# A change to a kernel

A Trainium2 kernel in raw Bass. Each change is traced through the code before it is run; then its result is given, and at the end why.

## The inputs

From the reference program:

~~~python
kernel_name = 'mk_adj_preln_d2_adj_r2_410171'
_drawn_inputs = setup_inputs
def setup_inputs(seed: int=0):
    np.random.seed(seed)
    _w = jnp.asarray
    def _rec_inputs():
        import jax
        import jax.numpy as jnp
        _gk = jax.random.key(seed)
        x = -0.0003929 + 0.9999 * jax.random.normal(jax.random.fold_in(_gk, 1), (8, 1024, 256), jnp.float32)
        _a = jax.random.bernoulli(jax.random.fold_in(_gk, 2), 0.00195312, (8, 1024, 1024))
        _a = jnp.logical_or(_a, jnp.swapaxes(_a, -1, -2))
        _a = jnp.logical_or(_a, jnp.eye(1024, dtype=bool))
        _af = _a.astype(jnp.float32)
        _af = _af * jax.random.uniform(jax.random.fold_in(_gk, 3), (8, 1024, 1024), jnp.float32, 0.05, 1)
        adj = _af
        return (x, adj)
    x, adj = _rec_inputs()
    def _L0_gnn_setup():
        import jax, jax.numpy as jnp
        import numpy as np
        B, N, C_IN, C_OUT = (8, 2048, 256, 256)
        key = jax.random.key(seed)
        k1, k2, k3, k4 = jax.random.split(key, 4)
        node_features = jax.random.normal(k1, (B, N, C_IN), dtype=jnp.float32)
        adj_matrix = jax.random.uniform(k2, (B, N, N), dtype=jnp.float32)
        W = jax.random.normal(k3, (C_IN, C_OUT), dtype=jnp.float32) / np.sqrt(C_IN)
        b = jax.random.normal(k4, (C_OUT,), dtype=jnp.float32) * 0.01
        return {'node_features': node_features, 'adj_matrix': adj_matrix, 'W': W, 'b': b}
    _L0_gnn_all = _L0_gnn_setup()
    _L0_gnn_in = {k: v for k, v in _L0_gnn_all.items() if k in ('W', 'b')}
    del _L0_gnn_all
    def _L1_gnn_setup():
        import jax, jax.numpy as jnp
        import numpy as np
        B, N, D = (8, 1024, 256)
        key = jax.random.key(seed)
        ks = jax.random.split(key, 8)
        scale = 0.5 / np.sqrt(D)
        x = jax.random.normal(ks[0], (B, N, D), dtype=jnp.float32)
        adj = jax.random.uniform(ks[1], (B, N, N), dtype=jnp.float32)
        Wq_w = jax.random.normal(ks[2], (D, D), dtype=jnp.float32) * scale
        Wk_w = jax.random.normal(ks[3], (D, D), dtype=jnp.float32) * scale
        Wv_w = jax.random.normal(ks[4], (D, D), dtype=jnp.float32) * scale
        Wq_b = jnp.zeros((D,), dtype=jnp.float32)
        Wk_b = jnp.zeros((D,), dtype=jnp.float32)
        Wv_b = jnp.zeros((D,), dtype=jnp.float32)
        return {'x': x, 'adj': adj, 'Wq_w': Wq_w, 'Wq_b': Wq_b, 'Wk_w': Wk_w, 'Wk_b': Wk_b, 'Wv_w': Wv_w, 'Wv_b': Wv_b}
    _L1_gnn_all = _L1_gnn_setup()
    _L1_gnn_in = {k: v for k, v in _L1_gnn_all.items() if k in ('Wq_w', 'Wq_b', 'Wk_w', 'Wk_b', 'Wv_w', 'Wv_b')}
    del _L1_gnn_all
    return {'x': x, 'adj': adj, 'L0_gnn_W': _L0_gnn_in['W'], 'L0_gnn_b': _L0_gnn_in['b'], 'L1_gnn_Wq_w': _L1_gnn_in['Wq_w'], 'L1_gnn_Wq_b': _L1_gnn_in['Wq_b'], 'L1_gnn_Wk_w': _L1_gnn_in['Wk_w'], 'L1_gnn_Wk_b': _L1_gnn_in['Wk_b'], 'L1_gnn_Wv_w': _L1_gnn_in['Wv_w'], 'L1_gnn_Wv_b': _L1_gnn_in['Wv_b']}
def setup_inputs(seed=0):
    import zlib
    import numpy as np
    out = dict(_drawn_inputs(seed))
    spreads = {'L1_gnn_Wq_b': (0.0, 0.1), 'L1_gnn_Wk_b': (0.0, 0.8), 'L1_gnn_Wv_b': (0.0, 0.1)}
    factors = {'L0_gnn_b': 6.888}
    for name, (base, spread) in spreads.items():
        noise = np.random.default_rng([zlib.crc32(name.encode()), seed]).standard_normal(out[name].shape)
        drawn = base * np.exp(spread * noise) if base else spread * noise
        out[name] = jnp.asarray(drawn.astype(out[name].dtype))
    for name, factor in factors.items():
        out[name] = (out[name] * factor).astype(out[name].dtype)
    return out
~~~

## The kernel

This version passes the check below. Parts that the changes do not touch are left out, as marked.

~~~python
import concourse.bass as bass
from concourse import mybir
from contextlib import ExitStack
F32 = mybir.dt.float32
F32R = mybir.dt.float32r
ALU = mybir.AluOpType
ACT = mybir.ActivationFunctionType
P = 128
EPS = 1e-5
AHEAD, LEAD = 4, 2
RING = 16 + AHEAD
HALVES = 6
SIDE = {(6, 1): ("y", 1, 0), (6, 3): ("y", 1, 1), (8, 1): ("h", 1, 0), (8, 3): ("h", 1, 1),
        (9, 3): ("v", 1, 0), (10, 3): ("v", 1, 1), (11, 2): ("z", 1, 0), (12, 1): ("z", 1, 1),
        (12, 3): ("v", 1, 2), (13, 2): ("v", 1, 3), (14, 1): ("y", 1, 2), (14, 3): ("y", 1, 3),
        (0, 2): ("h", 0, 2), (1, 1): ("h", 0, 3), (1, 3): ("z", 0, 2), (2, 2): ("z", 0, 3),
        (3, 1): ("v", 0, 4), (4, 1): ("v", 0, 5), (4, 3): ("v", 0, 6), (5, 2): ("v", 0, 7)}
SUMS = {1: [(1, 1)], 3: [(1, 2)], 4: [(1, 3)], 6: [(1, 4), (1, 5)], 8: [(1, 6)], 10: [(1, 7)], 14: [(2, 0)]}
H0 = {9: (2, 0), 10: (2, 1), 11: (2, 2), 12: (2, 3), 14: (2, 4), 0: (1, 5), 2: (1, 6), 3: (1, 7)}
XB = {11: (2, 0), 13: (2, 1), 1: (1, 2), 5: (1, 3)}
X1B = {8: (1, 0), 9: (1, 1), 0: (0, 2), 2: (0, 3)}
STATS = {3: (0, 2), 4: (2, 4), 8: (4, 6), 10: (6, 8)}
def build(nc, x, adj, w0, b0, wq, bq, wk, bk, wv, bv, out):
    B, N, C = x.shape
    CH = C // P
    Q = 512
    NC = N // Q
    KT = N // P
    QT = Q // P
    TILES = NC * KT
    VW = C + 2
    assert (CH, NC, KT, QT, TILES) == (2, 2, 8, 4, 16)
    G, R, W = 4, 32, Q // 4
    adj_v = adj.rearrange("b (c q k r) (h g w) -> b c h g r (q k) w", c=NC, q=G, k=QT, r=R, h=NC, g=G)
    nat_v = adj.rearrange("b (c g k r) m -> b c k g r m", c=NC, g=G, k=QT, r=R)
    x_v = x.rearrange("b (c g k r) d -> b c g r k d", c=NC, g=G, k=QT, r=R)
    out_v = out.rearrange("b (c g k r) d -> b c g r k d", c=NC, g=G, k=QT, r=R)
    LOAD = 16 * G
    with ExitStack() as ctx:
        def sb(name, shape, dt=F32):
            return ctx.enter_context(nc.sbuf_tensor(name, shape, dt))
        def ps(name, shape):
            return ctx.enter_context(nc.psum_tensor(name, shape, F32))
        def sem(name):
            return ctx.enter_context(nc.semaphore(name))
        rows = sb("rows", [P, 2, G * QT, W])
        nat = sb("nat", [P, 2, N])
        a_t = sb("a_t", [P, RING, Q])
        hi = sb("hi", [P, 4, Q], F32R)
        lo = sb("lo", [P, 4, Q], F32R)
# ... lines 51 to 56 left out
        rsum = sb("rsum", [P, KT])
        rinv0 = sb("rinv0", [P, QT])
# ... lines 59 to 77 left out
        nm1 = sb("nm1", [P, 2, 2])
        rstd1 = sb("rstd1", [P, 2, 2])
        nmr1 = sb("nmr1", [P, 2, 2])
        pad = sb("pad", [P, 1])
        ident = sb("ident", [P, P])
        ones = sb("ones", [P, P])
        ones_r = sb("ones_r", [P, P], F32R)
        sums = sb("sums", [P, Q])
        mhalf = sb("mhalf", [P, QT])
        w_hi = sb("w_hi", [P, CH, C], F32R)
        w_lo = sb("w_lo", [P, CH, C], F32R)
        m_hi = sb("m_hi", [P, CH, C], F32R)
        m_lo = sb("m_lo", [P, CH, C], F32R)
        wv_hi = sb("wv_hi", [P, CH, VW], F32R)
# ... lines 92 to 94 left out
        bqk = sb("bqk", [P, 2, CH])
# ... lines 96 to 98 left out
        w_f = xs[:, 16:18, :]
        wq_f = xs[:, 18:20, :]
        wk_f = xs[:, 20:22, :]
        wv_f = xs[:, 22:24, :]
        bank_t = ps("bank_t", [P, Q])
        bank_s = ps("bank_s", [P, Q])
        agg = ps("agg", [P, CH, Q])
        att = ps("att", [P, QT, Q])
        rows_in = [sem(f"rows_in{h}") for h in range(2)]
        nat_in = [sem(f"nat_in{u}") for u in range(2)]
        x_got = [sem(f"x_got{c}") for c in range(NC)]
        weights_in = sem("weights_in")
        biases_in = sem("biases_in")
        stored = sem("stored")
        ident_zero = sem("ident_zero")
        ident_ready = sem("ident_ready")
        ones_ready = sem("ones_ready")
        sums_done = sem("sums_done")
        sums_ready = sem("sums_ready")
        sums_turned = sem("sums_turned")
        bprod_ready = sem("bprod_ready")
        setup_pe = sem("setup_pe")
        setup_dve = sem("setup_dve")
        w_ready = sem("w_ready")
        weights_ready = sem("weights_ready")
        ah_done = sem("ah_done")
# ... lines 125 to 133 left out
        rsum_ready = sem("rsum_ready")
# ... lines 135 to 146 left out
        rinv0_ready = sem("rinv0_ready")
        ht_lo_ready = sem("ht_lo_ready")
        z_lo_ready = sem("z_lo_ready")
# ... lines 150 to 168 left out
        def nth(per, batch, n, by=1):
            return max((batch * per + n + 1) * by, 0)
        def x_tile(a, r):
            return (2 * a + r // QT) % HALVES * QT + r % QT
        def side_at(b, t, pos):
            if (t, pos) not in SIDE:
                return None
            kind, later, n = SIDE[(t, pos)]
            return (kind, b + later, n) if b + later < B else None
        def weight_buf(b, t):
            return t % 4 if b == B - 1 else t % 2
        def adj_buf(n):
            return n % 4 if n < TILES else 2 + n % 2
        def score_bank(b, t):
            return (bank_s[:, :], agg[:, 0], agg[:, 1])[t % 3] if b == B - 1 else bank_s[:, :]
        def side_bank(kind, n, x):
            if n > 0 or x >= (2 if kind in ("h", "z") else QT):
                return bank_t[:, :]
            return {"y": (bank_s[:, :], bank_t[:, :], att[:, 0], att[:, 1]),
                    "h": (bank_s[:, :], bank_t[:, :]),
                    "z": (att[:, 0], att[:, 1]),
                    "v": (att[:, 2], att[:, 3], bank_s[:, :], bank_t[:, :])}[kind][x]
        block = ctx.enter_context(nc.Block())
        @block.sync
        def _(sp):
            def load_rows(chunk):
                a, c, h = chunk // 4, chunk // 2 % 2, chunk % 2
                if chunk > 1:
                    sp.wait_ge(a_t_ready, 4 * (chunk - 1))
                for g in (0, 2, 1, 3):
                    sp.dma_start(rows[R * g:R * g + R, h], adj_v[a, c, h, g]).then_inc(rows_in[h], 16)
            def load_nat(a, k):
                unit = KT * a + k - QT
                if unit > 1:
                    sp.wait_ge(rsum_ready, unit - 1)
                for g in (0, 2, 1, 3):
                    sp.dma_start(nat[R * g:R * g + R, unit % 2],
                                 nat_v[a, k // QT, k % QT, g]).then_inc(nat_in[unit % 2], 16)
            def load_x(a, c):
                s = x_tile(a, QT * c)
                if 2 * a + c >= HALVES:
                    sp.wait_ge(stored, (2 * a + c - HALVES + 1) * LOAD)
                elif a == 2:
                    sp.wait_ge(setup_pe, 1)
                    sp.wait_ge(w_ready, 1)
                for g in (0, 2, 1, 3):
                    sp.dma_start(xs[R * g:R * g + R, s:s + QT], x_v[a, c, g]).then_inc(x_got[c], 16)
            def store(a, c):
                s = x_tile(a, QT * c)
                sp.wait_ge(out_ready, nth(NC, a, c, QT))
                for g in (0, 2, 1, 3):
                    sp.dma_start(out_v[a, c, g], xs[R * g:R * g + R, s:s + QT]).then_inc(stored, 16)
            for g in range(2):
                sp.dma_start(xs[R * g:R * g + R, 0:QT], x_v[0, 0, g]).then_inc(x_got[0], 16)
            for g in range(2):
                sp.dma_start(rows[R * g:R * g + R, 0], adj_v[0, 0, 0, g]).then_inc(rows_in[0], 16)
            for g in range(2):
                sp.dma_start(xs[R * g:R * g + R, QT:2 * QT], x_v[0, 1, g]).then_inc(x_got[1], 16)
            for g in range(2):
                sp.dma_start(rows[R * g:R * g + R, 1], adj_v[0, 0, 1, g]).then_inc(rows_in[1], 16)
            sp.dma_start(b0_all[:, :], b0.rearrange("(a d) -> a d", a=1)
                         .to_broadcast([P, C])).then_inc(biases_in, 16)
            sp.dma_start(bv_all[:, :], bv.rearrange("(a d) -> a d", a=1)
                         .to_broadcast([P, C])).then_inc(biases_in, 16)
            with nc.allow_non_contiguous_dma(reason="two vectors of 256 down the partitions"):
                sp.dma_start(bqk[:, 0], bq.rearrange("(t p) -> p t", p=P)).then_inc(biases_in, 16)
                sp.dma_start(bqk[:, 1], bk.rearrange("(t p) -> p t", p=P)).then_inc(biases_in, 16)
            for dst, src in ((w_f, w0), (wq_f, wq), (wk_f, wk), (wv_f, wv)):
                sp.dma_start(dst, src.rearrange("(t p) d -> p t d", p=P)).then_inc(weights_in, 16)
            load_rows(2)
            load_rows(3)
            load_nat(0, 4)
            load_nat(0, 5)
            load_x(1, 0)
            load_rows(4)
            load_x(1, 1)
            load_nat(0, 6)
            load_nat(0, 7)
            load_rows(5)
            load_nat(1, 0)
            load_nat(1, 1)
            load_rows(6)
            load_nat(1, 2)
# ... lines 252 to 268 left out
            for part in range(2):
                sp.wait_ge(out_ready, nth(NC, B - 1, 0, QT) + 2 * part + 2)
                for g in range(2):
                    sp.dma_start(out_v[B - 1, 1, g][:, 2 * part:2 * part + 2],
                                 xs[R * g:R * g + R, s + 2 * part:s + 2 * part + 2]).then_inc(stored, 16)
            sp.wait_ge(stored, nth(NC, B - 1, 0, LOAD) + 2 * LOAD)
        @block.gpsimd
        def _(pool):
            def rstd_x(a, c):
                pool.wait_ge(st0_ready, nth(NC, a, c))
                pool.wait_ge(h0_hi_ready, nth(KT, a - 1, QT * c + QT - 1))
                pool.tensor_tensor(rstd0[:, c], ve0[:, c], mhalf[:, 0:QT], ALU.pow).then_inc(pow0, 1)
                pool.wait_ge(pow0, nth(NC, a, c))
                pool.tensor_tensor(nmr0[:, c], nm0[:, c], rstd0[:, c], ALU.mult).then_inc(ln0_ready, 1)
            def rstd_x1(a, n):
                pool.wait_ge(st1_ready, nth(4, a, n))
                pool.tensor_tensor(rstd1[:, n % 2], ve1[:, n % 2], mhalf[:, 0:2],
                                   ALU.pow).then_inc(pow1, 1)
                pool.wait_ge(pow1, nth(4, a, n))
                pool.tensor_tensor(nmr1[:, n % 2], nm1[:, n % 2], rstd1[:, n % 2],
                                   ALU.mult).then_inc(ln1_ready, 1)
            def adj_lo(n):
                pool.wait_ge(a_hi_ready, n + 1)
                pool.tensor_tensor(lo[:, adj_buf(n)], a_t[:, n % RING], hi[:, adj_buf(n)],
                                   ALU.subtract).then_inc(a_lo_ready, 1)
            def add_b0(a, pair):
                s = x_tile(a, 2 * pair)
                pool.wait_ge(biases_in, 4 * 16)
                pool.wait_ge(h0_ready, nth(KT, a, 2 * pair + 1))
                pool.tensor_tensor(xs[:, s:s + 2], xs[:, s:s + 2],
                                   b0_all[:, None, :].to_broadcast([P, 2, C]),
                                   ALU.add).then_inc(xb_ready, 1)
            def add_bv(a, pair):
                s = x_tile(a, 2 * pair)
                pool.wait_ge(h1_ready, nth(KT, a, 2 * pair + 1))
                pool.tensor_tensor(xs[:, s:s + 2], xs[:, s:s + 2],
                                   bv_all[:, None, :].to_broadcast([P, 2, C]),
                                   ALU.add).then_inc(x1b_ready, 1)
            pool.memset(ident[:, :], 0.0).then_inc(ident_zero, 1)
            pool.memset(mhalf[:, :], -0.5)
            pool.wait_ge(ident_zero, 1)
            pool.affine_select(out=ident[:, :], in_=ident[:, :], compare_op=ALU.not_equal,
                               fill=1.0, base=0, pattern=[[-1, P]],
                               channel_multiplier=1).then_inc(ident_ready, 1)
            pool.wait_ge(ident_ready, 1)
            rstd_x(0, 0)
            adj_lo(0)
# ... lines 316 to 344 left out
            for b in range(B):
                for t in range(TILES):
                    if t in (7, 15) and b + 1 < B:
                        rstd_x1(b + 1, 1 if t == 7 else 3)
                    w = weight_buf(b, t)
                    pool.wait_ge(p_hi_ready, nth(TILES, b, t))
                    pool.tensor_tensor(lo[:, w], pf[:, t % 2], hi[:, w],
                                       ALU.subtract).then_inc(p_lo_ready, 1)
# ... lines 353 to 364 left out
        def _(act):
            def h0_relu(a, r):
                c, s = r // QT, x_tile(a, r)
                act.wait_ge(ln0_ready, nth(NC, a, c))
                act.wait_ge(h0_ready, nth(KT, a, r - 2))
                act.activation(hf[:, r % 2], xs[:, s], ACT.Relu,
                               bias=nmr0[:, c, r % QT:r % QT + 1],
                               scale=rstd0[:, c, r % QT:r % QT + 1]).then_inc(hf_ready, 1)
                act.wait_ge(ah_done, nth(TILES, a - 1, KT + r))
                act.activation(h0_hi[:, r], xs[:, s], ACT.Relu,
                               bias=nmr0[:, c, r % QT:r % QT + 1],
                               scale=rstd0[:, c, r % QT:r % QT + 1]).then_inc(h0_hi_ready, 1)
            def row_sums(a, k):
                unit = KT * a + k - QT
                act.wait_ge(nat_in[unit % 2], (unit // 2 + 1) * LOAD)
                act.wait_ge(rinv0_ready, nth(NC, a - 1, k // QT))
                act.activation(nat[:, unit % 2], nat[:, unit % 2], ACT.Copy,
                               accum_out=rsum[:, k:k + 1]).then_inc(rsum_ready, 1)
            def adj_hi(n):
                act.wait_ge(a_t_ready, n + 1)
                act.wait_ge(ah_done, max(n - 3, 0) if n < TILES else n - 1)
                act.activation(hi[:, adj_buf(n)], a_t[:, n % RING], ACT.Copy).then_inc(a_hi_ready, 1)
            def g_split(a, c):
                act.wait_ge(ah_done, nth(TILES, a, KT * c + KT - 1))
                for k in range(CH):
                    act.activation(g_hi[:, k], agg[:, k], ACT.Copy).then_inc(g_hi_ready, 1)
            def h1_relu(a, n):
                act.wait_ge(ln1_ready, nth(4, a, n))
                if n % 2 == 0:
                    act.wait_ge(ht_done, nth(4, a, n - 1))
                for k in range(2):
                    act.activation(h1[:, 2 * (n % 2) + k], xs[:, x_tile(a, 2 * n + k)], ACT.Relu,
                                   bias=nmr1[:, n % 2, k:k + 1],
                                   scale=rstd1[:, n % 2, k:k + 1]).then_inc(h1_ready, 1)
            def side_hi(side):
                if side is None or side[0] == "y":
                    return
                kind, a, n = side
                bank = side_bank(*side)
                cols = slice(Q * (n // 2), Q * (n // 2) + Q)
                if kind == "h":
                    act.wait_ge(ht_done, nth(4, a, n))
                    act.activation(ht_hi[:, n % 2, cols], bank, ACT.Copy).then_inc(ht_hi_ready, 1)
                elif kind == "z":
                    act.wait_ge(z_done, nth(4, a, n))
                    act.activation(z_hi[:, n % 2, cols], bank, ACT.Identity,
                                   bias=bz[:, n % 2:n % 2 + 1]).then_inc(z_hi_ready, 1)
                else:
                    act.wait_ge(v_done, nth(KT, a, n))
                    act.activation(v_hi[:, n, 0:C], bank[:, 0:C], ACT.Copy).then_inc(v_hi_ready, 1)
            for g in range(2, G):
                act.dma_start(xs[R * g:R * g + R, 0:QT], x_v[0, 0, g]).then_inc(x_got[0], 16)
            for g in range(2, G):
                act.dma_start(rows[R * g:R * g + R, 0], adj_v[0, 0, 0, g]).then_inc(rows_in[0], 16)
            for g in range(2, G):
                act.dma_start(xs[R * g:R * g + R, QT:2 * QT], x_v[0, 1, g]).then_inc(x_got[1], 16)
            for g in range(2, G):
                act.dma_start(rows[R * g:R * g + R, 1], adj_v[0, 0, 1, g]).then_inc(rows_in[1], 16)
            for n in range(KT):
                h0_relu(0, n)
                adj_hi(n)
            adj_hi(8)
            adj_hi(9)
            g_split(0, 0)
            act.wait_ge(sums_done, 1)
            act.activation(sums[:, :], bank_s[:, :], ACT.Copy).then_inc(sums_ready, 1)
            adj_hi(10)
            adj_hi(11)
            row_sums(0, 4)
            row_sums(0, 5)
            h1_relu(0, 0)
            adj_hi(12)
            adj_hi(13)
            h1_relu(0, 1)
            adj_hi(14)
            side_hi(("h", 0, 0))
            side_hi(("h", 0, 1))
            adj_hi(15)
            row_sums(0, 6)
            row_sums(0, 7)
            h0_relu(1, 0)
            side_hi(("z", 0, 0))
            side_hi(("z", 0, 1))
            h0_relu(1, 1)
            adj_hi(16)
            g_split(0, 1)
            for r in range(QT):
                side_hi(("v", 0, r))
            adj_hi(17)
            h0_relu(1, 2)
            h0_relu(1, 3)
            h1_relu(0, 2)
            h1_relu(0, 3)
# ... lines 458 to 461 left out
            for b in range(B):
                for t in range(TILES):
# ... lines 464 to 475 left out
                    act.wait_ge(p_ready, nth(TILES, b, t))
                    act.activation(hi[:, w], pf[:, t % 2], ACT.Copy).then_inc(p_hi_ready, 1)
                    n = TILES * (b + 1) + t + AHEAD
                    if n < TILES * B:
# ... lines 480 to 495 left out
        def _(dve):
            def h0_split(a, r):
                dve.wait_ge(hf_ready, nth(KT, a, r))
                dve.wait_ge(h0_hi_ready, nth(KT, a, r))
                dve.tensor_tensor(h0_lo[:, r], hf[:, r % 2], h0_hi[:, r],
                                  ALU.subtract).then_inc(h0_ready, 1)
            def stats_x(a, r0, r1):
                dve.wait_ge(x_got[r0 // QT], nth(1, a, 0, LOAD))
                for r in range(r0, r1):
                    dve.bn_stats(st0[:, r % QT], xs[:, x_tile(a, r)]).then_inc(bn0, 1)
                if r1 % QT:
                    return
                c = r0 // QT
                dve.wait_ge(bn0, nth(KT, a, r1 - 1))
                dve.memset(pad[:, :], 0.0)
                for r in range(QT):
                    dve.bn_aggr(mv0[:, c, r], st0[:, r]).then_inc(mv0_ready, 1)
                dve.wait_ge(ln0_ready, nth(NC, a - 1, c))
                dve.wait_ge(mv0_ready, nth(KT, a, QT * c + QT - 1))
                dve.tensor_scalar(ve0[:, c], mv0[:, c, :, 1], EPS, None, ALU.add)
                dve.tensor_scalar(nm0[:, c], mv0[:, c, :, 0], -1.0, None, ALU.mult).then_inc(st0_ready, 1)
            def transpose_tile(n):
                if n % QT == 0:
                    dve.wait_ge(rows_in[n // QT % 2], (n // QT // 2 + 1) * LOAD)
                cols = slice(R * (n % QT), R * (n % QT) + R)
                dve.transpose(a_t[:, n % RING].rearrange("p (k q r) -> p k q r", k=QT, q=G),
                              rows[:, n // QT % 2, :, cols].rearrange("p (q k) r -> p k q r", q=G),
                              ).then_inc(a_t_ready, 1)
            def g_rest(a, c):
                for k in range(CH):
                    dve.wait_ge(g_hi_ready, nth(4, a, 2 * c + k))
                    dve.tensor_tensor(g_lo[:, k], agg[:, k], g_hi[:, k],
                                      ALU.subtract).then_inc(g_lo_ready, 1)
            def invert_sums(a, c):
                if a > 0 or c > 0:
                    dve.wait_ge(rsum_ready, nth(KT, a, QT * c + QT - 1 - QT))
                    dve.reciprocal(rinv0[:, :], rsum[:, QT * c:QT * c + QT]).then_inc(rinv0_ready, 1)
                else:
                    dve.wait_ge(sums_turned, 1)
                    dve.reciprocal(rinv0[:, :], bank_t[:, 0:QT]).then_inc(rinv0_ready, 1)
            def layer0_end(a, n):
                bank = side_bank("y", a, n)
                dve.wait_ge(y_done, nth(4, a, n))
                dve.wait_ge(rinv0_ready, nth(NC, a, n // 2))
                dve.wait_ge(xb_ready, nth(4, a, n))
                for k in range(2):
                    r = 2 * n + k
                    s = x_tile(a, r)
                    ins = dve.scalar_tensor_tensor(xs[:, s], bank[:, C * k:C * k + C],
                                                   rinv0[:, r % QT:r % QT + 1], xs[:, s],
                                                   ALU.mult, ALU.add)
                ins.then_inc(x1_ready, 1)
                dve.wait_ge(x1_ready, nth(4, a, n))
                for k in range(2):
                    dve.bn_stats(st1[:, k], xs[:, x_tile(a, 2 * n + k)]).then_inc(bn1, 1)
                dve.wait_ge(bn1, nth(KT, a, 2 * n + 1))
                dve.memset(pad[:, :], 0.0)
                for k in range(2):
                    dve.bn_aggr(mv1[:, n % 2, k], st1[:, k]).then_inc(mv1_ready, 1)
                dve.wait_ge(mv1_ready, nth(KT, a, 2 * n + 1))
                dve.tensor_scalar(ve1[:, n % 2], mv1[:, n % 2, :, 1], EPS, None, ALU.add)
                dve.tensor_scalar(nm1[:, n % 2], mv1[:, n % 2, :, 0], -1.0, None,
                                  ALU.mult).then_inc(st1_ready, 1)
            def side_lo(side):
# ... lines 560 to 570 left out
                elif kind == "z":
                    dve.wait_ge(z_hi_ready, nth(4, a, n))
                    dve.scalar_tensor_tensor(z_lo[:, n % 2, cols], bank, bz[:, n % 2:n % 2 + 1],
                                             z_hi[:, n % 2, cols], ALU.add,
                                             ALU.subtract).then_inc(z_lo_ready, 1)
                else:
                    dve.wait_ge(v_hi_ready, nth(KT, a, n))
# ... lines 578 to 581 left out
            def output(a, c):
                dve.wait_ge(pv_done, nth(TILES, a, KT * c + KT - 1))
                dve.wait_ge(x1b_ready, nth(4, a, 2 * c + 1))
                dve.reciprocal(rinv1[:, :], att[:, :, C]).then_inc(rinv1_ready, 1)
                dve.wait_ge(rinv1_ready, nth(NC, a, c))
                for r in range(QT):
                    s = x_tile(a, QT * c + r)
                    dve.scalar_tensor_tensor(xs[:, s], att[:, r, 0:C], rinv1[:, r:r + 1],
                                             xs[:, s], ALU.mult, ALU.add).then_inc(out_ready, 1)
            def output_last():
                a, c = B - 1, NC - 1
                dve.wait_ge(x1b_ready, nth(4, a, 3))
                for r in range(QT):
                    s = x_tile(a, QT * c + r)
                    dve.wait_ge(last_row, r + 1)
                    dve.reciprocal(rinv1[:, r:r + 1], att[:, r, C:C + 1]).then_inc(rinv1_ready, 1)
                    dve.wait_ge(rinv1_ready, nth(NC, a, c - 1) + r + 1)
                    dve.scalar_tensor_tensor(xs[:, s], att[:, r, 0:C], rinv1[:, r:r + 1],
                                             xs[:, s], ALU.mult, ALU.add).then_inc(out_ready, 1)
            links = [0]
            def link(ins):
                links[0] += 1
                ins.then_inc(setup_dve, 1)
                dve.wait_ge(setup_dve, links[0])
            def split_w():
                dve.wait_ge(biases_in, 4 * 16)
                dve.wait_ge(weights_in, 4 * 16)
                dve.tensor_tensor(bprod[:, :], bqk[:, 0], bqk[:, 1], ALU.mult).then_inc(bprod_ready, 1)
                link(dve.tensor_copy(w_hi[:, :, :], w_f))
                dve.tensor_tensor(w_lo[:, :, :], w_f, w_hi[:, :, :], ALU.subtract).then_inc(w_ready, 1)
            def split_products(k):
                dve.wait_ge(setup_pe, 1)
                dve.tensor_copy(m_hi[:, k], att[:, k, 0:C])
                link(dve.tensor_copy(wv_hi[:, k, 0:C + 1], att[:, CH + k, 0:C + 1]))
                dve.tensor_tensor(m_lo[:, k], att[:, k, 0:C], m_hi[:, k], ALU.subtract)
                dve.tensor_tensor(wv_lo[:, k, 0:C + 1], att[:, CH + k, 0:C + 1],
                                  wv_hi[:, k, 0:C + 1], ALU.subtract)
                if k:
                    link(dve.tensor_copy(bz[:, :], att[:, 0, C:C + CH]))
                    dve.tensor_copy(s0[:, :], att[:, 0, C + CH:C + CH + 1]).then_inc(weights_ready, 1)
                    dve.wait_ge(weights_ready, 1)
            dve.memset(ones[:, :], 1.0)
            dve.memset(ones_r[:, :].bitcast(F32), 1.0).then_inc(ones_ready, 1)
            dve.memset(v_hi[:, :, C:VW].bitcast(F32), 1.0)
            dve.memset(wv_hi[:, :, C + 1:VW].bitcast(F32), 0.0)
            dve.memset(wv_lo[:, :, C + 1:VW].bitcast(F32), 0.0)
            stats_x(0, 0, 4)
            transpose_tile(0)
            transpose_tile(1)
            h0_split(0, 0)
            transpose_tile(2)
            stats_x(0, 4, 8)
            h0_split(0, 1)
            for r in range(2, 7):
                transpose_tile(r + 1)
                h0_split(0, r)
            h0_split(0, 7)
            split_w()
            transpose_tile(8)
            transpose_tile(9)
            g_rest(0, 0)
            transpose_tile(10)
            transpose_tile(11)
            split_products(0)
            invert_sums(0, 0)
            layer0_end(0, 0)
            transpose_tile(12)
            layer0_end(0, 1)
            split_products(1)
            transpose_tile(13)
            stats_x(1, 0, 4)
            transpose_tile(14)
            side_lo(("h", 0, 0))
            side_lo(("h", 0, 1))
            transpose_tile(15)
# ... lines 657 to 701 left out
        def _(pe):
            def three(dst, l_hi, l_lo, r_hi, r_lo, start, stop):
                n = r_lo.shape[-1]
                pe.matmul(dst, l_hi, r_hi, start=start, stop=False)
                pe.matmul(dst[:, 0:n], l_hi, r_lo, start=False, stop=False)
                return pe.matmul(dst, l_lo, r_hi, start=False, stop=stop)
            def weight_products():
                pe.wait_ge(bprod_ready, 1)
                pe.wait_ge(biases_in, 4 * 16)
                pe.wait_ge(weights_in, 4 * 16)
                for k in range(CH):
                    ch = slice(P * k, P * k + P)
                    for o in range(CH):
                        pe.matmul(att[:, k, 0:C], wk_f[:, o, ch], wq_f[:, o, :],
                                  start=(o == 0), stop=(o == CH - 1))
                    for o in range(CH):
                        pe.transpose(att[:, CH + k, P * o:P * o + P], wv_f[:, o, ch], ident[:, :])
                    for o in range(CH):
                        pe.matmul(att[:, CH + k, C:C + 1], wk_f[:, o, ch], bqk[:, 0, o:o + 1],
                                  start=(o == 0), stop=(o == CH - 1))
                for k in range(CH):
                    for o in range(CH):
                        pe.matmul(att[:, 0, C + k:C + k + 1], wq_f[:, o, P * k:P * k + P],
                                  bqk[:, 1, o:o + 1], start=(o == 0), stop=(o == CH - 1))
                for o in range(CH):
                    mm = pe.matmul(att[:, 0, C + CH:C + CH + 1], ones[:, :], bprod[:, o:o + 1],
                                   start=(o == 0), stop=(o == CH - 1))
                mm.then_inc(setup_pe, 1)
            def sum_rows(n):
                pe.matmul(bank_s[:, :], ones_r[:, :], hi[:, adj_buf(n)], start=(n == 0), stop=False)
                return pe.matmul(bank_s[:, :], ones_r[:, :], lo[:, adj_buf(n)], start=False,
                                 stop=(n == KT - 1))
            def turn_sums():
                pe.wait_ge(sums_ready, 1)
                for k in range(QT):
                    mm = pe.matmul(bank_t[:, k:k + 1], sums[0:1, P * k:P * k + P], ones[0:1, 0:1],
                                   start=True, stop=True)
                mm.then_inc(sums_turned, 1)
            def scores(b, t):
                c, kt = t // KT, t % KT
                if b == B - 1 and t in (1, 2):
                    pe.wait_ge(g_lo_ready, nth(4, b, 3))
                elif b == B - 1 and t > 2:
                    pe.wait_ge(p_ready, nth(TILES, b, t - 3))
                else:
                    pe.wait_ge(p_ready, nth(TILES, b, t - 1))
                if b == 0 and t == 0:
                    pe.wait_ge(v_lo_ready, nth(KT, b, 2))
                if kt % QT == 0 and c == 0:
                    pe.wait_ge(z_lo_ready, nth(4, b, 2 * (kt // QT) + 1))
                rows_t = slice(P * kt, P * kt + P)
                for k in range(CH):
                    mm = three(score_bank(b, t), z_hi[:, k, rows_t], z_lo[:, k, rows_t],
                               ht_hi[:, k, Q * c:Q * c + Q], ht_lo[:, k, Q * c:Q * c + Q],
                               k == 0, k == CH - 1)
                mm.then_inc(s_done, 1)
            def aggregate(n):
                a, tile = n // TILES, n % TILES
                m = tile % KT
                if m == 0:
                    pe.wait_ge(g_lo_ready, nth(4, a, 2 * (tile // KT) - 1))
                if tile < KT:
                    pe.wait_ge(h0_ready, nth(KT, a, m))
                pe.wait_ge(a_lo_ready, n + 1)
                if n < KT:
                    mm = sum_rows(n)
                    if n == KT - 1:
                        mm.then_inc(sums_done, 1)
                for k in range(CH):
                    ch = slice(P * k, P * k + P)
                    mm = three(agg[:, k], h0_hi[:, m, ch], h0_lo[:, m, ch],
                               hi[:, adj_buf(n)], lo[:, adj_buf(n)], m == 0, m == KT - 1)
                mm.then_inc(ah_done, 1)
            def values(b, t):
                kt, w = t % KT, weight_buf(b, t)
# ... lines 777 to 781 left out
                for r in range(QT):
# ... lines 783 to 786 left out
                               v_hi[:, kt], v_lo[:, kt], kt == 0, kt == KT - 1)
                    if b == B - 1 and t == TILES - 1:
                        mm.then_inc(last_row, 1)
                if b < B - 1 or t < TILES - 1:
                    mm.then_inc(pv_done, 1)
            def bank_free(kind, a, n):
                if a == 0 and kind == "y" and n == 0:
                    pe.wait_ge(sums_ready, 1)
                elif a == 0 and kind == "y" and n == 1:
                    pe.wait_ge(rinv0_ready, 1)
                elif a == 0 and kind == "y":
                    pe.wait_ge(z_lo_ready, n - 1)
                elif a == 0 and kind == "h" and n < 2:
                    pe.wait_ge(x1_ready, n + 1)
                elif a == 0 and kind == "h" and n == 2:
                    pe.wait_ge(v_lo_ready, 4)
                elif a == 0 and kind == "z" and n < 2 or a == 0 and kind == "v" and n < 2:
                    pe.wait_ge(weights_ready, 1)
                elif a == 0 and kind == "v" and n in (2, 3):
                    pe.wait_ge(ht_lo_ready, n - 1)
                elif kind == "y" and n % 2 == 0:
                    pe.wait_ge(v_lo_ready, nth(KT, a, 2 * n - 1))
                elif kind == "y":
                    pe.wait_ge(x1_ready, nth(4, a, n - 1))
                elif kind == "h" and n % 2 == 0:
                    pe.wait_ge(x1_ready, nth(4, a, n + 1))
                elif kind == "h":
                    pe.wait_ge(ht_lo_ready, nth(4, a, n - 1))
                elif kind == "z" and n == 0:
                    pe.wait_ge(v_lo_ready, nth(KT, a, 1))
                elif kind == "z" and n == 2:
                    pe.wait_ge(ht_lo_ready, nth(4, a, 3))
                elif kind == "z":
                    pe.wait_ge(z_lo_ready, nth(4, a, n - 1))
                elif n == 0:
                    pe.wait_ge(ht_lo_ready, nth(4, a, 1))
                elif n in (2, 4):
                    pe.wait_ge(z_lo_ready, nth(4, a, n - 1))
                else:
                    pe.wait_ge(v_lo_ready, nth(KT, a, n - 1))
            def side(op):
                if op is None:
                    return
                kind, a, n = op
                bank = side_bank(*op)
                if kind == "y":
                    pe.wait_ge(w_ready, 1)
                    pe.wait_ge(g_lo_ready, nth(4, a, 2 * (n // 2) + 1))
                    bank_free(*op)
                    for r in range(2):
                        q = slice(P * (2 * (n % 2) + r), P * (2 * (n % 2) + r) + P)
                        for k in range(CH):
                            mm = three(bank[:, C * r:C * r + C], g_hi[:, k, q], g_lo[:, k, q],
                                       w_hi[:, k], w_lo[:, k], k == 0, k == CH - 1)
                    mm.then_inc(y_done, 1)
                elif kind == "h":
                    pe.wait_ge(h1_ready, nth(KT, a, QT * (n // 2) + QT - 1))
                    bank_free(*op)
                    for r in range(QT):
                        mm = pe.transpose(bank[:, P * r:P * r + P],
                                          h1[:, r, P * (n % 2):P * (n % 2) + P], ident[:, :])
                    mm.then_inc(ht_done, 1)
                elif kind == "z":
                    dd = slice(P * (n % 2), P * (n % 2) + P)
                    cols = slice(Q * (n // 2), Q * (n // 2) + Q)
                    bank_free(*op)
                    for k in range(CH):
                        pe.wait_ge(ht_lo_ready, nth(4, a, 2 * (n // 2) + k))
                        mm = three(bank, m_hi[:, k, dd], m_lo[:, k, dd],
                                   ht_hi[:, k, cols], ht_lo[:, k, cols], k == 0, k == CH - 1)
                    mm.then_inc(z_done, 1)
                else:
                    pe.wait_ge(ht_lo_ready, nth(4, a, 2 * (n // QT) + 1))
                    bank_free(*op)
                    rows_n = slice(P * n, P * n + P)
                    for k in range(CH):
                        mm = three(bank[:, 0:VW], ht_hi[:, k, rows_n], ht_lo[:, k, rows_n],
                                   wv_hi[:, k], wv_lo[:, k], k == 0, k == CH - 1)
                    mm.then_inc(v_done, 1)
            pe.wait_ge(ident_ready, 1)
            pe.wait_ge(ones_ready, 1)
            for n in range(8):
                aggregate(n)
            weight_products()
            turn_sums()
            side(("y", 0, 0))
            side(("y", 0, 1))
            for n in range(8, 12):
                aggregate(n)
            side(("h", 0, 0))
            side(("h", 0, 1))
# ... lines 878 to 911 left out
_INS = ["x", "adj", "L0_gnn_W", "L0_gnn_b", "L1_gnn_Wq_w", "L1_gnn_Wq_b", "L1_gnn_Wk_w",
        "L1_gnn_Wk_b", "L1_gnn_Wv_w", "L1_gnn_Wv_b"]
def kernel(**inputs):
# ... lines 915 to 919 left out
    for name in _INS:
        a = _np.ascontiguousarray(inputs[name])
        arrays[f"in_{name}_dram"] = a
        args.append(nc.dram_tensor(f"in_{name}_dram", a.shape, mybir.dt.from_np(a.dtype),
                                   kind="ExternalInput").ap())
    out = nc.dram_tensor("out_dram", inputs["x"].shape, F32, kind="ExternalOutput").ap()
# ... lines 926 to 929 left out
~~~

## The check

Each version is built for the chip and then run in the instruction-level simulator with its race detector on. The run must end, and the outputs must be finite and agree with the reference within bounds. A version can fail by a data race, a semaphore race, a deadlock, NaN or inf, wrong values, a read of memory that it has not written, or a refusal by the build. The simulator fills memory that was never written with NaN and refuses most reads of bytes that still belong to an earlier tile.

## Change 1, to the kernel above

~~~diff
--- before.py
+++ after.py
@@ -81,8 +81,6 @@
         pad = sb("pad", [P, 1])
         ident = sb("ident", [P, P])
         ones = sb("ones", [P, P])
-        ones_r = sb("ones_r", [P, P], F32R)
-        sums = sb("sums", [P, Q])
         mhalf = sb("mhalf", [P, QT])
         w_hi = sb("w_hi", [P, CH, C], F32R)
         w_lo = sb("w_lo", [P, CH, C], F32R)
@@ -109,13 +107,11 @@
         x_got = [sem(f"x_got{c}") for c in range(NC)]
         weights_in = sem("weights_in")
         biases_in = sem("biases_in")
+        broadcasts_in = sem("broadcasts_in")
         stored = sem("stored")
         ident_zero = sem("ident_zero")
         ident_ready = sem("ident_ready")
-        ones_ready = sem("ones_ready")
-        sums_done = sem("sums_done")
-        sums_ready = sem("sums_ready")
-        sums_turned = sem("sums_turned")
+        nat_first = [sem(f"nat_first{k}") for k in range(2)]
         bprod_ready = sem("bprod_ready")
         setup_pe = sem("setup_pe")
         setup_dve = sem("setup_dve")
@@ -198,9 +194,15 @@
                 for g in (0, 2, 1, 3):
                     sp.dma_start(rows[R * g:R * g + R, h], adj_v[a, c, h, g]).then_inc(rows_in[h], 16)
             def load_nat(a, k):
-                unit = KT * a + k - QT
+                if a == 0 and k < 2:
+                    for g in (0, 2, 1, 3):
+                        sp.dma_start(a_t[R * g:R * g + R, 16 + 2 * k:18 + 2 * k],
+                                     nat_v[a, 0, k, g].rearrange("r (j m) -> r j m", j=2)
+                                     ).then_inc(nat_first[k], 16)
+                    return
+                unit = KT * a + k - 2
                 if unit > 1:
-                    sp.wait_ge(rsum_ready, unit - 1)
+                    sp.wait_ge(rsum_ready, unit + 1)
                 for g in (0, 2, 1, 3):
                     sp.dma_start(nat[R * g:R * g + R, unit % 2],
                                  nat_v[a, k // QT, k % QT, g]).then_inc(nat_in[unit % 2], 16)
@@ -220,6 +222,11 @@
                     sp.dma_start(out_v[a, c, g], xs[R * g:R * g + R, s:s + QT]).then_inc(stored, 16)
             for g in range(2):
                 sp.dma_start(xs[R * g:R * g + R, 0:QT], x_v[0, 0, g]).then_inc(x_got[0], 16)
+            for dst, src in ((wk_f, wk), (wq_f, wq)):
+                sp.dma_start(dst, src.rearrange("(t p) d -> p t d", p=P)).then_inc(weights_in, 16)
+            with nc.allow_non_contiguous_dma(reason="two vectors of 256 down the partitions"):
+                sp.dma_start(bqk[:, 0], bq.rearrange("(t p) -> p t", p=P)).then_inc(biases_in, 16)
+                sp.dma_start(bqk[:, 1], bk.rearrange("(t p) -> p t", p=P)).then_inc(biases_in, 16)
             for g in range(2):
                 sp.dma_start(rows[R * g:R * g + R, 0], adj_v[0, 0, 0, g]).then_inc(rows_in[0], 16)
             for g in range(2):
@@ -227,21 +234,20 @@
             for g in range(2):
                 sp.dma_start(rows[R * g:R * g + R, 1], adj_v[0, 0, 1, g]).then_inc(rows_in[1], 16)
             sp.dma_start(b0_all[:, :], b0.rearrange("(a d) -> a d", a=1)
-                         .to_broadcast([P, C])).then_inc(biases_in, 16)
+                         .to_broadcast([P, C])).then_inc(broadcasts_in, 16)
             sp.dma_start(bv_all[:, :], bv.rearrange("(a d) -> a d", a=1)
-                         .to_broadcast([P, C])).then_inc(biases_in, 16)
-            with nc.allow_non_contiguous_dma(reason="two vectors of 256 down the partitions"):
-                sp.dma_start(bqk[:, 0], bq.rearrange("(t p) -> p t", p=P)).then_inc(biases_in, 16)
-                sp.dma_start(bqk[:, 1], bk.rearrange("(t p) -> p t", p=P)).then_inc(biases_in, 16)
-            for dst, src in ((w_f, w0), (wq_f, wq), (wk_f, wk), (wv_f, wv)):
-                sp.dma_start(dst, src.rearrange("(t p) d -> p t d", p=P)).then_inc(weights_in, 16)
+                         .to_broadcast([P, C])).then_inc(broadcasts_in, 16)
             load_rows(2)
+            load_nat(0, 0)
+            load_nat(0, 1)
             load_rows(3)
-            load_nat(0, 4)
-            load_nat(0, 5)
+            load_nat(0, 2)
+            load_nat(0, 3)
             load_x(1, 0)
             load_rows(4)
             load_x(1, 1)
+            load_nat(0, 4)
+            load_nat(0, 5)
             load_nat(0, 6)
             load_nat(0, 7)
             load_rows(5)
@@ -293,7 +299,7 @@
                                    ALU.subtract).then_inc(a_lo_ready, 1)
             def add_b0(a, pair):
                 s = x_tile(a, 2 * pair)
-                pool.wait_ge(biases_in, 4 * 16)
+                pool.wait_ge(broadcasts_in, 2 * 16)
                 pool.wait_ge(h0_ready, nth(KT, a, 2 * pair + 1))
                 pool.tensor_tensor(xs[:, s:s + 2], xs[:, s:s + 2],
                                    b0_all[:, None, :].to_broadcast([P, 2, C]),
@@ -375,7 +381,13 @@
                                bias=nmr0[:, c, r % QT:r % QT + 1],
                                scale=rstd0[:, c, r % QT:r % QT + 1]).then_inc(h0_hi_ready, 1)
             def row_sums(a, k):
-                unit = KT * a + k - QT
+                if a == 0 and k < 2:
+                    act.wait_ge(nat_first[k], LOAD)
+                    first = a_t[:, 16 + 2 * k:18 + 2 * k].rearrange("p j m -> p (j m)")
+                    act.activation(first, first, ACT.Copy,
+                                   accum_out=rsum[:, k:k + 1]).then_inc(rsum_ready, 1)
+                    return
+                unit = KT * a + k - 2
                 act.wait_ge(nat_in[unit % 2], (unit // 2 + 1) * LOAD)
                 act.wait_ge(rinv0_ready, nth(NC, a - 1, k // QT))
                 act.activation(nat[:, unit % 2], nat[:, unit % 2], ACT.Copy,
@@ -414,40 +426,50 @@
                     act.activation(v_hi[:, n, 0:C], bank[:, 0:C], ACT.Copy).then_inc(v_hi_ready, 1)
             for g in range(2, G):
                 act.dma_start(xs[R * g:R * g + R, 0:QT], x_v[0, 0, g]).then_inc(x_got[0], 16)
+            for dst, src in ((wv_f, wv), (w_f, w0)):
+                act.dma_start(dst, src.rearrange("(t p) d -> p t d", p=P)).then_inc(weights_in, 16)
             for g in range(2, G):
                 act.dma_start(rows[R * g:R * g + R, 0], adj_v[0, 0, 0, g]).then_inc(rows_in[0], 16)
             for g in range(2, G):
                 act.dma_start(xs[R * g:R * g + R, QT:2 * QT], x_v[0, 1, g]).then_inc(x_got[1], 16)
             for g in range(2, G):
                 act.dma_start(rows[R * g:R * g + R, 1], adj_v[0, 0, 1, g]).then_inc(rows_in[1], 16)
-            for n in range(KT):
+            for n in range(3):
+                h0_relu(0, n)
+            adj_hi(0)
+            h0_relu(0, 3)
+            for n in range(1, 4):
+                adj_hi(n)
+            for n in range(4, KT):
                 h0_relu(0, n)
                 adj_hi(n)
             adj_hi(8)
             adj_hi(9)
+            row_sums(0, 0)
+            row_sums(0, 1)
             g_split(0, 0)
-            act.wait_ge(sums_done, 1)
-            act.activation(sums[:, :], bank_s[:, :], ACT.Copy).then_inc(sums_ready, 1)
+            row_sums(0, 2)
+            row_sums(0, 3)
             adj_hi(10)
             adj_hi(11)
-            row_sums(0, 4)
-            row_sums(0, 5)
             h1_relu(0, 0)
             adj_hi(12)
             adj_hi(13)
             h1_relu(0, 1)
+            row_sums(0, 4)
             adj_hi(14)
             side_hi(("h", 0, 0))
             side_hi(("h", 0, 1))
             adj_hi(15)
-            row_sums(0, 6)
-            row_sums(0, 7)
+            row_sums(0, 5)
             h0_relu(1, 0)
             side_hi(("z", 0, 0))
             side_hi(("z", 0, 1))
+            row_sums(0, 6)
             h0_relu(1, 1)
             adj_hi(16)
             g_split(0, 1)
+            row_sums(0, 7)
             for r in range(QT):
                 side_hi(("v", 0, r))
             adj_hi(17)
@@ -527,12 +549,8 @@
                     dve.tensor_tensor(g_lo[:, k], agg[:, k], g_hi[:, k],
                                       ALU.subtract).then_inc(g_lo_ready, 1)
             def invert_sums(a, c):
-                if a > 0 or c > 0:
-                    dve.wait_ge(rsum_ready, nth(KT, a, QT * c + QT - 1 - QT))
-                    dve.reciprocal(rinv0[:, :], rsum[:, QT * c:QT * c + QT]).then_inc(rinv0_ready, 1)
-                else:
-                    dve.wait_ge(sums_turned, 1)
-                    dve.reciprocal(rinv0[:, :], bank_t[:, 0:QT]).then_inc(rinv0_ready, 1)
+                dve.wait_ge(rsum_ready, nth(KT, a, QT * c + QT - 1))
+                dve.reciprocal(rinv0[:, :], rsum[:, QT * c:QT * c + QT]).then_inc(rinv0_ready, 1)
             def layer0_end(a, n):
                 bank = side_bank("y", a, n)
                 dve.wait_ge(y_done, nth(4, a, n))
@@ -604,7 +622,7 @@
                 ins.then_inc(setup_dve, 1)
                 dve.wait_ge(setup_dve, links[0])
             def split_w():
-                dve.wait_ge(biases_in, 4 * 16)
+                dve.wait_ge(biases_in, 2 * 16)
                 dve.wait_ge(weights_in, 4 * 16)
                 dve.tensor_tensor(bprod[:, :], bqk[:, 0], bqk[:, 1], ALU.mult).then_inc(bprod_ready, 1)
                 link(dve.tensor_copy(w_hi[:, :, :], w_f))
@@ -621,33 +639,34 @@
                     dve.tensor_copy(s0[:, :], att[:, 0, C + CH:C + CH + 1]).then_inc(weights_ready, 1)
                     dve.wait_ge(weights_ready, 1)
             dve.memset(ones[:, :], 1.0)
-            dve.memset(ones_r[:, :].bitcast(F32), 1.0).then_inc(ones_ready, 1)
             dve.memset(v_hi[:, :, C:VW].bitcast(F32), 1.0)
             dve.memset(wv_hi[:, :, C + 1:VW].bitcast(F32), 0.0)
             dve.memset(wv_lo[:, :, C + 1:VW].bitcast(F32), 0.0)
             stats_x(0, 0, 4)
+            split_w()
+            h0_split(0, 0)
+            h0_split(0, 1)
+            h0_split(0, 2)
             transpose_tile(0)
             transpose_tile(1)
-            h0_split(0, 0)
             transpose_tile(2)
+            h0_split(0, 3)
             stats_x(0, 4, 8)
-            h0_split(0, 1)
-            for r in range(2, 7):
-                transpose_tile(r + 1)
+            transpose_tile(3)
+            split_products(0)
+            for r in range(4, 8):
+                transpose_tile(r)
                 h0_split(0, r)
-            h0_split(0, 7)
-            split_w()
             transpose_tile(8)
             transpose_tile(9)
             g_rest(0, 0)
             transpose_tile(10)
             transpose_tile(11)
-            split_products(0)
+            split_products(1)
             invert_sums(0, 0)
             layer0_end(0, 0)
             transpose_tile(12)
             layer0_end(0, 1)
-            split_products(1)
             transpose_tile(13)
             stats_x(1, 0, 4)
             transpose_tile(14)
@@ -707,7 +726,7 @@
                 return pe.matmul(dst, l_lo, r_hi, start=False, stop=stop)
             def weight_products():
                 pe.wait_ge(bprod_ready, 1)
-                pe.wait_ge(biases_in, 4 * 16)
+                pe.wait_ge(biases_in, 2 * 16)
                 pe.wait_ge(weights_in, 4 * 16)
                 for k in range(CH):
                     ch = slice(P * k, P * k + P)
@@ -727,16 +746,6 @@
                     mm = pe.matmul(att[:, 0, C + CH:C + CH + 1], ones[:, :], bprod[:, o:o + 1],
                                    start=(o == 0), stop=(o == CH - 1))
                 mm.then_inc(setup_pe, 1)
-            def sum_rows(n):
-                pe.matmul(bank_s[:, :], ones_r[:, :], hi[:, adj_buf(n)], start=(n == 0), stop=False)
-                return pe.matmul(bank_s[:, :], ones_r[:, :], lo[:, adj_buf(n)], start=False,
-                                 stop=(n == KT - 1))
-            def turn_sums():
-                pe.wait_ge(sums_ready, 1)
-                for k in range(QT):
-                    mm = pe.matmul(bank_t[:, k:k + 1], sums[0:1, P * k:P * k + P], ones[0:1, 0:1],
-                                   start=True, stop=True)
-                mm.then_inc(sums_turned, 1)
             def scores(b, t):
                 c, kt = t // KT, t % KT
                 if b == B - 1 and t in (1, 2):
@@ -763,10 +772,6 @@
                 if tile < KT:
                     pe.wait_ge(h0_ready, nth(KT, a, m))
                 pe.wait_ge(a_lo_ready, n + 1)
-                if n < KT:
-                    mm = sum_rows(n)
-                    if n == KT - 1:
-                        mm.then_inc(sums_done, 1)
                 for k in range(CH):
                     ch = slice(P * k, P * k + P)
                     mm = three(agg[:, k], h0_hi[:, m, ch], h0_lo[:, m, ch],
@@ -790,12 +795,8 @@
                 if b < B - 1 or t < TILES - 1:
                     mm.then_inc(pv_done, 1)
             def bank_free(kind, a, n):
-                if a == 0 and kind == "y" and n == 0:
-                    pe.wait_ge(sums_ready, 1)
-                elif a == 0 and kind == "y" and n == 1:
-                    pe.wait_ge(rinv0_ready, 1)
-                elif a == 0 and kind == "y":
-                    pe.wait_ge(z_lo_ready, n - 1)
+                if a == 0 and kind == "y":
+                    pe.wait_ge(z_lo_ready, max(n - 1, 0))
                 elif a == 0 and kind == "h" and n < 2:
                     pe.wait_ge(x1_ready, n + 1)
                 elif a == 0 and kind == "h" and n == 2:
@@ -864,11 +865,9 @@
                                    wv_hi[:, k], wv_lo[:, k], k == 0, k == CH - 1)
                     mm.then_inc(v_done, 1)
             pe.wait_ge(ident_ready, 1)
-            pe.wait_ge(ones_ready, 1)
+            weight_products()
             for n in range(8):
                 aggregate(n)
-            weight_products()
-            turn_sums()
             side(("y", 0, 0))
             side(("y", 0, 1))
             for n in range(8, 12):
~~~

### Trace

1. Hunks in order.
 - `ones_r` and `sums` are dropped.
 - Semaphore `broadcasts_in` and the pair `nat_first` are added. `ones_ready`, `sums_done`, `sums_ready` and `sums_turned` are dropped.
 - `load_nat(0, 0)` and `load_nat(0, 1)` land in `a_t` slots 16..19. `unit` becomes `KT * a + k - 2`, with the wait at `unit + 1`.
 - Weight and `bqk` loads move forward over two queues. The broadcast vectors move to `broadcasts_in`. The SP order of `load_nat` changes.
 - `add_b0` waits on `broadcasts_in`.
 - `row_sums` gains the staged branch, and the ACT order changes.
 - `invert_sums` always reads `rsum`.
 - `split_w` waits for 32. The DVE order changes.
 - PE runs `weight_products` first and loses `sum_rows` and `turn_sums`. `bank_free` for first-batch "y" changes.

2. Load counts. `biases_in` receives only the two `bqk` loads, 32, and both printed waits ask for `2 * 16`. `broadcasts_in` receives `b0_all` and `bv_all`, 32, and `add_b0` asks for 32. `weights_in` receives wk and wq from SP and wv and w0 from ACT, 64, and the waits ask for 64. Each wait is for the full total, so the order between the two queues does not matter; the Trainium skill's DMA page says only the full count means all data landed. `add_bv` has no wait of its own, but stands behind `add_b0` on the same queue and also depends on `h1_ready`, which follows that add.

3. Are `xs` tiles 16..23 overwritten while they hold weights? `load_x(2, 0)` targets `x_tile(2, 0) = 16` and waits for `setup_pe` 1 and `w_ready` 1. The PE reads end at `setup_pe`; the DVE reads of `w_f` end at `w_lo`, which increments `w_ready`. Batch 0 uses tiles 0..7 and batch 1 uses 8..15. The early loads meet no other user.

4. Who orders `ones` before PE now that `wait_ge(ones_ready, 1)` is gone? The only printed reader is the last group of `weight_products`, which begins with `pe.wait_ge(bprod_ready, 1)`. The DVE issues `memset(ones)` first, then `stats_x(0, 0, 4)`, then the `bprod` multiply that increments. The skill's Vector page adds that a next DVE op does not start until the pipeline empties, absent the unheld case. Between memset and `bprod` also stand waits on the DVE's own `bn0` and `mv0_ready`, so the memset is long complete. `ident` is covered by `ident_ready`.

5. Staging in `a_t`. Slots 16, 17 take k=0 and slots 18, 19 take k=1: 2 × 512 floats equal one row of 1024. The source `nat_v[a, 0, k, g]` is [32, 1024], split to [32, 2, 512], matching the destination. The Copy runs in place on a flat [128, 1024] view of contiguous columns. Tiles 0..15 occupy slots 0..15, so nothing else is there yet. The next writer is `transpose_tile(16)`. It has no wait on `rsum_ready` itself, but the DVE passes `invert_sums(0, 0)` first, which waits for `nth(8, 0, 3) = 4`, meaning both staged sums have finished. The transposes are issued in tile order and tile 15 already follows that wait. This closes the reuse.

6. The `nat` ring. k=2 is unit 0 and k=3 is unit 1, with no wait needed. k=4 is unit 2, buffer 0, waiting for `rsum_ready` 3: sums of k=0, 1, 2, the last being the buffer's reader. k=7 is unit 5, buffer 1, waiting for 6, the sum of k=5. Batch 1, k=0 is unit 6, waiting for 7, the sum of (0, 6). For (7, 7), unit 61, the count 62 is the sum of unit 59. `nat_in` asks for `(unit // 2 + 1) * 64`, equal to the loads made in that buffer. `invert_sums` asks 4 for half 0 and 8 for half 1, then 12 and 16: eight sums per batch, so counts and columns agree.

7. Row mapping. Partition 32g+r, column 4c+k of `rsum` holds row c·512 + g·128 + k·32 + r, as `x_v` places x and as the transposed columns `k q r` place queries. The values are the same sums formerly made by matmul.

8. Opening cycle check. ACT `h0_relu(0, 2)` needs `h0_ready` 1; DVE gives it after `split_w`, which waits only for DMA and for the DVE's own copy. `adj_hi(0)` needs transpose 0, after three splits whose relus all precede it on ACT. `h0_split(0, 3)` needs `h0_relu(0, 3)`, after `adj_hi(0)`; transpose 0 is earlier. `adj_hi(3)` needs transpose 3, after `stats_x(0, 4, 8)`, which waits for no relu. `split_products(0)` needs `setup_pe`, which needs `bprod_ready` and weights, both earlier. `h0_relu(0, 4)` needs `ln0_ready` 2 from Pool. Pool's lines are partly left out; any `adj_lo` ahead of `rstd_x(0, 1)` in a passing order is at most tile 3, and ACT issues those highs before the relu. `hf` slots remain guarded by `h0_ready` at r-1.

9. Middle. SP issues staged loads after `a_t_ready` 4, and k=2, 3 after 8. ACT `row_sums(0, 0)` follows `adj_hi(9)`, which needs transposes 8, 9 from `load_rows(2)`, ahead of the staged loads. `g_split(0, 0)` needs `ah_done` 8, then DVE `g_rest` continues to transposes 10, 11. `load_rows(4)` needs 12, and `load_nat(0, 4)` needs sum 3, which ACT reaches without either. `invert_sums(0, 0)` needs sum 4 from `row_sums(0, 3)`, independent of DVE past `g_rest`.

10. Later. `load_nat(0, 6)` needs sum 5, before `adj_hi(14)`. `load_nat(0, 7)` needs sum 6, after `adj_hi(15)`; `load_rows(4)` for tiles 16..19 was issued earlier, so `adj_hi(16)` is not starved. `load_rows(5)` serves tiles 20 on and is held only by sum 6 and transpose 15. Sum 8 now follows `g_split(0, 1)`. Could DVE's `invert_sums(0, 1)` stand before transpose 16 or the z lows and close a cycle? Those DVE lines are left out. The first printed users need the inverse for y(0, 2) and y(0, 3), which themselves need `g_rest(0, 1)` after `g_split(0, 1)`; nothing printed closes a cycle.

11. PSUM. `weight_products` now fills `att` first; `aggregate` uses `agg`, y(0, 0) uses `bank_s`, y(0, 1) `bank_t`, both now first uses, so the zero waits are sound. `z` n=0, 1 and `v` n=0, 1 wait for `weights_ready`, raised after the last read of `att` in `split_products(1)`. y(0, 2) in `att[:, 0]` waits for `z_lo_ready` 1, y(0, 3) for 2. Each bank has one engine at a time. `links` counts 1, 2, 3, 4 in issue order.

12. `h1`, `hi` and `lo` reuse still follow `ht_done` and `ah_done`; removing `sum_rows` only removes readers. Space shrinks by 2.5 KiB a partition.

13. Weighing: no printed fault. The riskiest new access is the DMA into `a_t` slots 16..19, closed by `dve.wait_ge(rsum_ready, nth(KT, a, QT * c + QT - 1))` before tile 16. What remains is a possible cycle around sum 8 in unseen DVE order. The forecast is a pass.

Verdict before the run: it passes the check (chance of passing: 86 in 100).

### Result

The version passed the check. It also gave the right result on a Trainium2 chip.

## Why change 1 passed

A near version failed with a semaphore race:

~~~text
SemaphoreRace: Activation (I-1656) waits for semaphore $112 nat_first >= 64, which can be met by SP (I-71) (incremented it to 16), SP (I-72) (incremented it to 32), SP (I-73) (incremented it to 48), SP (I-74) (incremented it to 64) and also by SP (I-75) (incremented it to 80), SP (I-76) (incremented it to 96), SP (I-77) (incremented it to 112), SP (I-78) (incremented it to 128): on hardware the wait may pass after either.
~~~

From that version to this one:

~~~diff
--- before.py
+++ after.py
@@ -112,5 +112,5 @@
         ident_zero = sem("ident_zero")
         ident_ready = sem("ident_ready")
-        nat_first = sem("nat_first")
+        nat_first = [sem(f"nat_first{k}") for k in range(2)]
         bprod_ready = sem("bprod_ready")
         setup_pe = sem("setup_pe")
@@ -199,5 +199,5 @@
                         sp.dma_start(a_t[R * g:R * g + R, 16 + 2 * k:18 + 2 * k],
                                      nat_v[a, 0, k, g].rearrange("r (j m) -> r j m", j=2)
-                                     ).then_inc(nat_first, 16)
+                                     ).then_inc(nat_first[k], 16)
                     return
                 unit = KT * a + k - 2
@@ -383,5 +383,5 @@
             def row_sums(a, k):
                 if a == 0 and k < 2:
-                    act.wait_ge(nat_first, (k + 1) * LOAD)
+                    act.wait_ge(nat_first[k], LOAD)
                     first = a_t[:, 16 + 2 * k:18 + 2 * k].rearrange("p j m -> p (j m)")
                     act.activation(first, first, ACT.Copy,
~~~

The easiest place to break was the completion of the two staged loads. `load_nat(0, 0)` and `load_nat(0, 1)` stand next to each other on SP with no wait between them, so their eight DMAs can be in flight together. Each group of four raises its own semaphore by 64 through `.then_inc(nat_first[k], 16)`, and ACT asks for exactly that total with `act.wait_ge(nat_first[k], LOAD)`.

The near version raised one `nat_first` for both and waited for `(k + 1) * LOAD`. Its message says the wait for 64 can be met by I-71 to I-74 and also by I-75 to I-78. Those are likely the DMAs of k=0 and of k=1, so k=1 completions could stand in for missing k=0 rows. The deciding rule is on the Trainium skill's DMA page, and the message agrees with it: two DMAs in flight must not share a semaphore when a wait covers only one of them and the other's increments are ordered neither after that wait nor after the increments it counts.

The `nat` ring needs no more than two semaphores. A buffer is reloaded only after `sp.wait_ge(rsum_ready, unit + 1)`, which includes the sum that read it. The staged slots 16 to 19 return to the transposes only after `invert_sums(0, 0)` has waited for four sums, and that call precedes `transpose_tile(16)`.

The trace in hindsight. The slot reuse in step 5 and the counts in step 6 recount correctly: unit 2 waits for 3, unit 5 for 6, unit 6 for 7, and unit 61 for 62. The reasons cover the most fragile place only in part. Step 1 lists `nat_first` as a pair, but no later step asks why two are needed or checks `act.wait_ge(nat_first[k], LOAD)`, and step 13 names slot reuse as the riskiest access instead. Steps 8 and 10 leaned on left-out Pool and DVE lines. The pass settles their open doubts about a cycle for this build, including the one around the eighth sum.

To carry over. When a change issues two loads back to back and waits for each separately, check that each has its own completion semaphore, or that the wait asks for the total of everything in flight on it, or that every increment the wait does not count is ordered after the wait or after the increments it counts.
